# Earlier bf16 pre-conversion of expert weights: new unit selection, piecewise DRAM layout, split conversion semaphores, and earlier loads of the upper weight-ring slots

A Trainium2 kernel in raw Bass for eight cores, reviewed for correctness before it was run.

## The reference

~~~python
import numpy as np
import jax
import jax.numpy as jnp
def _softmax(x, axis=-1):
    return jax.nn.softmax(x, axis=axis)
def _gelu(x):
    return jax.nn.gelu(x, approximate=True)
def _silu(x):
    return jax.nn.silu(x)
def _sigmoid(x):
    return jax.nn.sigmoid(x)
def _layernorm(x, axis=-1, eps=1e-5):
    m = jnp.mean(x, axis=axis, keepdims=True)
    v = jnp.var(x, axis=axis, keepdims=True)
    return (x - m) / jnp.sqrt(v + eps)
def _scatter_add(tgt, idx, src, axis=0):
    return tgt.at[idx].add(src)
def _segment_sum(src, seg, n):
    return jax.ops.segment_sum(src, seg, n)
kernel_name = 'mk_seq_preln_d1_jaxref_1024_1388f6'
def setup_inputs(seed: int = 0):
    np.random.seed(seed)
    _w = jnp.asarray
    def _L0_attn_setup():
        import jax, jax.numpy as jnp
        import numpy as np
        HIDDEN = 1024
        B, S = (8, 2048)
        key = jax.random.key(seed)
        k_in, k_w, k_b = jax.random.split(key, 3)
        inputs = jax.random.normal(k_in, (B, S, HIDDEN), dtype=jnp.float32)
        Wq = jax.random.normal(k_w, (HIDDEN, HIDDEN), dtype=jnp.float32) / np.sqrt(HIDDEN)
        bq = jax.random.normal(k_b, (HIDDEN,), dtype=jnp.float32) * 0.01
        return {'inputs': inputs, 'Wq': Wq, 'bq': bq}
    _L0_attn_in = _L0_attn_setup()
    def _L0_ffn_setup():
        import jax, jax.numpy as jnp
        import numpy as np
        E = 32
        K = 4
        H = 1024
        I = 768
        ROUTED_SCALING_FACTOR = 1.0
        key = jax.random.key(seed)
        k0, k1, k2, k3, k4, k5 = jax.random.split(key, 6)
        return {'hidden_states': jax.random.normal(k0, (1, 2048, H), jnp.float32), 'gate_w': jax.random.normal(k1, (E, H), jnp.float32) * 0.02, 'w1': jax.random.normal(k2, (E, H, I), jnp.float32) * 0.02, 'w3': jax.random.normal(k3, (E, H, I), jnp.float32) * 0.02, 'w2': jax.random.normal(k4, (E, I, H), jnp.float32) * 0.02, 'e_bias': jax.random.normal(k5, (E,), jnp.float32) * 0.02}
    _L0_ffn_in = _L0_ffn_setup()
    _d = {
        "L0_attn_inputs": _L0_attn_in["inputs"],
        "L0_attn_Wq": _L0_attn_in["Wq"],
        "L0_attn_bq": _L0_attn_in["bq"],
        "L0_ffn_gate_w": _L0_ffn_in["gate_w"],
        "L0_ffn_w1": _L0_ffn_in["w1"],
        "L0_ffn_w3": _L0_ffn_in["w3"],
        "L0_ffn_w2": _L0_ffn_in["w2"],
        "L0_ffn_e_bias": _L0_ffn_in["e_bias"],
    }
    _x0 = _d["L0_attn_inputs"]
    _d["L0_attn_inputs"] = jax.random.normal(jax.random.fold_in(jax.random.key(seed), 1), (8, 2048, 1024), dtype=_x0.dtype)
    del _x0
    return _d
def reference(L0_attn_inputs, L0_attn_Wq, L0_attn_bq, L0_ffn_gate_w, L0_ffn_w1, L0_ffn_w3, L0_ffn_w2, L0_ffn_e_bias):
    def _L0_attn_ref(inputs, Wq, bq):
        import jax, jax.numpy as jnp
        import numpy as np
        HIDDEN = 1024
        B, S = (8, 2048)
        Q = jnp.einsum('bsh,hd->bsd', inputs, Wq) + bq
        K = Q
        V = Q
        scale = 1.0 / jnp.sqrt(jnp.float32(HIDDEN))
        scores = jnp.einsum('bqh,bkh->bqk', Q, K) * scale
        probs = jax.nn.softmax(scores, axis=-1)
        out = jnp.einsum('bqk,bkh->bqh', probs, V)
        return out
    def _L0_ffn_ref(hidden_states, gate_w, w1, w3, w2, e_bias):
        import jax, jax.numpy as jnp
        import numpy as np
        E = 32
        K = 4
        H = 1024
        I = 768
        ROUTED_SCALING_FACTOR = 1.0
        orig_shape = hidden_states.shape
        x = hidden_states.reshape(-1, orig_shape[-1])
        T = x.shape[0]
        router_logits = x @ gate_w.T
        scores = jax.nn.sigmoid(router_logits.astype(jnp.float32))
        _, topk_ids = jax.lax.top_k(scores + e_bias[None, :], K)
        topk_w = jnp.take_along_axis(scores, topk_ids, axis=1)
        topk_w = topk_w / jnp.sum(topk_w, axis=1, keepdims=True)
        combine = jnp.zeros((T, E), jnp.float32).at[jnp.arange(T)[:, None], topk_ids].add(topk_w)
        g = jnp.einsum('th,ehi->tei', x, w1)
        u = jnp.einsum('th,ehi->tei', x, w3)
        a = jax.nn.silu(g) * u * combine[:, :, None].astype(x.dtype)
        out = jnp.einsum('tei,eih->th', a, w2)
        out = out * ROUTED_SCALING_FACTOR
        return out.reshape(orig_shape)
    x = L0_attn_inputs
    x = x + _L0_attn_ref(_layernorm(x, axis=-1), L0_attn_Wq, L0_attn_bq)
    x = x + _L0_ffn_ref(_layernorm(x, axis=-1), L0_ffn_gate_w, L0_ffn_w1, L0_ffn_w3, L0_ffn_w2, L0_ffn_e_bias)
    return x
~~~

## The kernel before

This version passed the check below.

Parts that the change does not touch are left out, as marked.

~~~python
import numpy as np
import ml_dtypes
from contextlib import ExitStack
import concourse.bass as bass
import concourse.mybir as mybir
from concourse.bass_utils import run_bass_kernel_spmd
F32 = mybir.dt.float32
BF16 = mybir.dt.bfloat16
U32 = mybir.dt.uint32
I32 = mybir.dt.int32
AF = mybir.ActivationFunctionType
ALU = mybir.AluOpType
AX = mybir.AxisListType
T = 2048
NT = 16
H = 1024
NH = 8
E = 32
KTOP = 4
ID = 768
NI = 6
EPS = 1e-5
SCALE = 1.0 / 32.0
NB = 3
CAP = NB * 128
NCOL = NB * E
TROWS = T + CAP
UNIT = NH * ID
NP_UNITS = 7
NR_UNITS = 4
RING = NP_UNITS + NR_UNITS
XR = 4
CONV = tuple(range(RING + 3, 3 * E, 6))[:14]
MAGIC = 1597463007.0
class Prog:
    ENGINES = ("tensor", "vector", "scalar", "sync", "gpsimd")
    def __init__(self):
        self.ops = {e: [] for e in self.ENGINES}
        self.n = {}
        self.seen = {e: {} for e in self.ENGINES}
    def cnt(self, sem):
        return (sem, self.n.get(sem, 0))
    def put(self, eng, fn, waits=(), inc=None, by=1, branches=False):
        w = {}
        for tok in waits:
            if tok is None or tok[1] <= 0:
                continue
            s, v = tok
            if self.seen[eng].get(s, 0) >= v:
                continue
            w[s] = max(w.get(s, 0), v)
        for s, v in w.items():
            self.seen[eng][s] = v
        self.ops[eng].append((w, fn, inc, by, branches))
        if inc is None:
            return None
        self.n[inc] = self.n.get(inc, 0) + by
        return (inc, self.n[inc])
    def v(self, fn, *waits):
        return self.put("vector", fn, [self.cnt("V")] + list(waits), "V")
    def s(self, fn, *waits):
        return self.put("scalar", fn, [self.cnt("S")] + list(waits), "S")
    def t(self, fn, *waits):
        return self.put("tensor", fn, waits, "T")
    def g(self, fn, *waits):
        return self.put("gpsimd", fn, [self.cnt("G")] + list(waits), "G")
    def d(self, fn, sem, *waits, eng="sync"):
        return self.put(eng, fn, waits, sem, 16)
def free_ap(ap2d, dims):
    return bass.AP(ap2d.tensor, ap2d.offset, [list(ap2d.ap[0])] + [list(x) for x in dims])
def build_nc():
    nc = bass.Bass("TRN2", target_bir_lowering=False)
    xd = nc.dram_tensor("xd", [T, H], F32, kind="ExternalInput").ap()
    wqd = nc.dram_tensor("wqd", [128, NH * H], F32, kind="ExternalInput").ap()
    bqd = nc.dram_tensor("bqd", [128, H], F32, kind="ExternalInput").ap()
    gwd = nc.dram_tensor("gwd", [128, NH * E], F32, kind="ExternalInput").ap()
    ebd = nc.dram_tensor("ebd", [128, E], F32, kind="ExternalInput").ap()
    idfd = nc.dram_tensor("idfd", [128, 128], F32, kind="ExternalInput").ap()
    idbd = nc.dram_tensor("idbd", [128, 128], BF16, kind="ExternalInput").ap()
    ubd = nc.dram_tensor("ubd", [128, 128], BF16, kind="ExternalInput").ap()
    iod = nc.dram_tensor("iod", [128, E], U32, kind="ExternalInput").ap()
    tkd = nc.dram_tensor("tkd", [128, NT * KTOP * 2], U32, kind="ExternalInput").ap()
    mid = nc.dram_tensor("mid", [128, NCOL * 2], U32, kind="ExternalInput").ap()
    w1d = nc.dram_tensor("w1d", [E, 128, UNIT], F32, kind="ExternalInput").ap()
    w3d = nc.dram_tensor("w3d", [E, 128, UNIT], F32, kind="ExternalInput").ap()
    w2d = nc.dram_tensor("w2d", [E, 128, UNIT], F32, kind="ExternalInput").ap()
    outd = nc.dram_tensor("out", [TROWS, H], F32, kind="ExternalOutput").ap()
    xnd = nc.dram_tensor("xnd", [T, H], BF16, kind="Internal").ap()
    wcd = nc.dram_tensor("wcd", [len(CONV), 128, UNIT], BF16, kind="Internal").ap()
    mtd = nc.dram_tensor("mtd", [128 * 512, 2], U32, kind="Internal").ap()
# ... lines 91 to 94 left out
    with st:
        def sb(name, cols, dt, stack=st):
            return stack.enter_context(nc.sbuf_tensor(name, [128, cols], dt))
# ... lines 98 to 117 left out
        t_m = sb("t_m", 2 * 3 * E, BF16)
        wp = sb("wp", NP_UNITS * UNIT, BF16)
        qt = sb("qt", NH * T, BF16, att)
        vq = sb("vq", NT * H, BF16, att)
        xb = sb("xb", XR * H, F32, att)
        wq = sb("wq", NH * H, BF16, pha)
        lnf = sb("lnf", 2 * H, BF16, pha)
        lnt = sb("lnt", 2 * H, BF16, pha)
        bq = sb("bq", H, F32, pha)
        pha.close()
        pb = sb("pb", 2 * T, BF16, att)
        pt = sb("pt", 2 * T, BF16, att)
        x2t = sb("x2t", 2 * H, F32, att)
        xn = sb("xn", 2 * H, BF16, att)
        att.close()
        wr = sb("wr", NR_UNITS * UNIT, BF16)
        xg = sb("xg", 2 * NB * H, BF16)
        xgt = sb("xgt", 2 * NH * CAP, BF16)
        at = sb("at", 2 * NI * CAP, BF16)
        sil = sb("sil", 2 * CAP, BF16)
        yb = sb("yb", 6 * H, F32)
        pss = st.enter_context(nc.psum_tensor("pss", [128, 2048], F32))
        ptr = st.enter_context(nc.psum_tensor("ptr", [128, 1024], F32))
        pav = st.enter_context(nc.psum_tensor("pav", [128, 1024], F32))
        names = ["T", "S", "V", "G", "dV", "dC", "dI", "dB", "dW0", "dW1", "dMI", "dSC", "dML", "dY", "dG0", "dG1"]
        names += [f"dX{i}" for i in range(XR)] + [f"dO{i}" for i in range(XR)]
        names += ["dN0", "dN1"] + [f"dU{i}" for i in range(RING)]
        names += [f"dH{k}" for k in range(len(CONV))]
        sems = {n: st.enter_context(nc.semaphore(n)) for n in names}
        bounds = {}
        def bound(e, n):
            if n not in bounds:
                bounds[n] = e.to_reg(n)
            return bounds[n]
        def col(c0, n=1):
            return t_st[:, c0:c0 + n]
        C_MV = 0
        C_RSTD = 32
        C_NMR = 48
        C_BN = 64
        C_TMP = 88
        C_Z = 104
        C_NB = 108
        C_RCP = 112
        C_MX = 114
        def load_x(j, *waits):
            s = j % XR
            return p.d(lambda e: e.dma_start(out=xb[:, s * H:(s + 1) * H],
                                             in_=xd[j * 128:(j + 1) * 128, :]),
                       f"dX{s}", *waits)
        x_tok = {}
        x_tok[0] = load_x(0)
        t_id = p.d(lambda e: e.dma_start(out=c_idb[:, :], in_=idbd), "dI", eng="scalar")
        t_wq = {}
        for h in range(2):
            t_wq[h] = p.d(lambda e, h=h: e.dma_start(
                out=wq[:, h * NH * 512:(h + 1) * NH * 512],
                in_=wqd[:, h * NH * 512:(h + 1) * NH * 512]), f"dW{h}", eng="gpsimd")
        for j in range(1, XR):
            x_tok[j] = load_x(j)
        t_bq = p.d(lambda e: e.dma_start(out=bq[:, :], in_=bqd), "dB")
        mtv = mtd.rearrange("(q c) w -> q c w", q=128)
        rt_consts = ((c_idf, idfd), (c_ub, ubd), (c_gw, gwd), (c_eb, ebd), (c_io, iod), (t_tok, tkd))
        def routing_constants(*waits):
            for dst, src in rt_consts:
                p.d(lambda e, dst=dst, src=src: e.dma_start(out=dst[:, :], in_=src), "dC", *waits)
            return p.cnt("dC"), p.d(lambda e: e.dma_start(
                out=mtv[:, 0:NCOL, :], in_=mid.rearrange("q (c w) -> q c w", w=2)), "dMI")
        p.v(lambda e: e.memset(c_onf[:, :], 1.0))
        p.v(lambda e: e.memset(c_onb[:, :], 1.0))
        p.v(lambda e: e.memset(t_m[:, :], 0.0))
        p.v(lambda e: e.memset(c_eps[:, :], EPS))
        v_const = p.v(lambda e: e.memset(c_scl[:, :], SCALE))
        wsrc = (w1d, w3d, w2d)
        u_tok = {}
        def unit_ap(u, off, n):
            s = u % RING
            if s < NP_UNITS:
                return wp[:, s * UNIT + off:s * UNIT + off + n]
            s -= NP_UNITS
            return wr[:, s * UNIT + off:s * UNIT + off + n]
        def convert_unit(k, *waits):
            e_i, i = divmod(CONV[k], 3)
            p.d(lambda e: e.dma_start(out=wcd[k, :, :], in_=wsrc[i][e_i, :, :]), "dV", *waits,
                eng="gpsimd")
        def load_unit(u, *waits):
            if u in CONV:
                k = CONV.index(u)
                u_tok[u] = p.d(lambda e: e.dma_start(out=unit_ap(u, 0, UNIT), in_=wcd[k, :, :]),
                               f"dH{k}", p.cnt("dV"), *waits)
                return
            e_i, i = divmod(u, 3)
            u_tok[u] = p.d(lambda e: e.dma_start(out=unit_ap(u, 0, UNIT),
                                                 in_=wsrc[i][e_i, :, :]),
                           f"dU{u % RING}", *waits, eng="gpsimd")
        def bn(j, slot, *waits):
            a = xb[:, slot * H:(slot + 1) * H]
            b = C_BN + (j % 2) * 12
            p.v(lambda e: e.bn_stats(col(b, 6), a[:, 0:512]), *waits)
            p.v(lambda e: e.bn_stats(col(b + 6, 6), a[:, 512:1024]))
            return p.v(lambda e: e.bn_aggr(col(C_MV + 2 * j, 2), col(b, 12)))
        def rstd_work(j0, n):
            var = free_ap(t_st[:, C_MV + 2 * j0 + 1:C_MV + 2 * j0 + 2], [[2, n]])
            mean = free_ap(t_st[:, C_MV + 2 * j0:C_MV + 2 * j0 + 1], [[2, n]])
            r = col(C_RSTD + j0, n)
            nm = col(C_NMR + j0, n)
            vv = col(C_TMP, n)
            h = col(C_TMP + 4, n)
            q = col(C_TMP + 8, n)
            work = [
                lambda e: e.tensor_scalar_add(vv, var, EPS),
                lambda e: e.tensor_scalar(h.bitcast(I32), vv.bitcast(I32), 1, None,
                                          ALU.arith_shift_right),
# ... lines 231 to 250 left out
        tle_tok = {}
        q_tok = {}
        qe_tok = {}
        tq_tok = {}
# ... lines 255 to 264 left out
        def a_stats(tiles):
            for j in tiles:
                bn(j, j % XR, x_tok[j])
            j0, n = tiles[0], len(tiles)
            var = free_ap(t_st[:, C_MV + 2 * j0 + 1:C_MV + 2 * j0 + 2], [[2, n]])
            mean = free_ap(t_st[:, C_MV + 2 * j0:C_MV + 2 * j0 + 1], [[2, n]])
            s_sd = p.s(lambda e: e.activation(col(C_TMP, n), var, AF.Sqrt, bias=c_eps[:, :]),
                       p.cnt("V"))
            p.v(lambda e: e.reciprocal(col(C_RSTD + j0, n), col(C_TMP, n)), s_sd)
            v_r = p.v(lambda e: e.scalar_tensor_tensor(
                col(C_NMR + j0, n), mean, -1.0, col(C_RSTD + j0, n), ALU.mult, ALU.mult))
            for j in tiles:
# ... lines 277 to 281 left out
                if j + XR < NT:
                    x_tok[j + XR] = load_x(j + XR, ln_tok[j])
                    if j % 2 == 0:
                        load_unit(j // 2, x_tok[j + XR])
        def a_tl(j):
            b = j % 2
# ... lines 288 to 291 left out
            tle_tok[j] = p.s(lambda e: e.copy(lnt[:, b * H:(b + 1) * H], dst),
                             tl_tok[j], q_tok.get(j - 2))
        def a_q(j):
            b = j % 2
            def mm(e, h):
# ... lines 297 to 301 left out
                return ins
            p.put("tensor", lambda e: mm(e, 0), [tle_tok[j], t_wq[0], qe_tok.get(j - 2)])
            q_tok[j] = p.t(lambda e: mm(e, 1), t_wq[1])
            qe_tok[j] = p.v(lambda e: e.tensor_tensor(
                vq[:, j * H:(j + 1) * H], pss[:, b * 1024:(b + 1) * 1024], bq[:, :], ALU.add),
                q_tok[j], t_bq)
        def a_tq(j):
            b = j % 2
            dst = pav[:, b * 512:(b + 1) * 512].bitcast(BF16)
            tq_tok[j] = p.t(transposes(
                dst, lambda k: vq[:, j * H + k * 128:j * H + (k + 1) * 128], NH, c_idb[:, :]),
                qe_tok[j], tqe_tok.get(j - 2))
            tqe_tok[j] = p.s(lambda e: e.copy(
                fm(qt, j), dst.rearrange("p (c t) -> p c t", c=NH)), tq_tok[j])
        groups = [[0], [1], [2, 3], [4, 5], [6, 7], [8, 9], [10, 11], [12, 13], [14, 15]]
        ready = 0
        gi = 0
        while gi < 2:
            a_stats(groups[gi])
            gi += 1
        a_tl(0)
        for j in range(NT):
            if j + 1 < NT:
                a_tl(j + 1)
            if gi < len(groups) and groups[gi][0] <= j + 2:
                a_stats(groups[gi])
                gi += 1
            a_q(j)
            if j >= 1:
                a_tq(j - 1)
        a_tq(NT - 1)
        for u in range((NT - XR) // 2, NP_UNITS):
            load_unit(u, x_tok[NT - 1])
        tc_all, t_mi = routing_constants(ln_tok[NT - XR - 1])
        pha_v = p.cnt("V")
        pha_s = p.cnt("S")
        pha_t = p.cnt("T")
        tr_tok[-2] = tle_tok[NT - 2]
        tr_tok[-1] = tle_tok[NT - 1]
        def srep_mm(e):
            for c in range(NH):
                ins = e.matmul(pss[:, 0:E], c_onf[:, :], c_gw[:, c * E:(c + 1) * E],
                               start=(c == 0), stop=(c == NH - 1))
            return ins
        t_sr = p.t(srep_mm, v_const, tc_all, qe_tok[NT - 2])
        s_sr = p.s(lambda e: e.copy(c_srep[:, :], pss[:, 0:E]), t_sr)
        s_tok = {}
        max_tok = {}
        exp_tok = {}
        ptj_tok = {}
        pte_tok = {}
        av_tok = {}
        x2_tok = {}
        bn_tok = {}
        xj_tok = {}
        xe_tok = {}
        rt_tok = {}
# ... lines 359 to 365 left out
        def s_half(j, h):
# ... lines 367 to 374 left out
            w = [exp_tok[(j - 1, h)]] if j else [tqe_tok[NT - 1], s_sr, qe_tok[NT - 1]]
            s_tok[(j, h)] = p.t(mm, *w)
        def softmax(j):
            o = (j % 2) * 2
            for h in range(2):
                max_tok[(j, h)] = p.v(lambda e, h=h: e.tensor_reduce(
                    col(C_MX + o + h), pss[:, h * 1024:(h + 1) * 1024], AX.X, ALU.max,
                    negate=True),
                    s_tok[(j, h)], exp_tok.get((j - 2, 1)))
            v_nb = p.v(lambda e: e.scalar_tensor_tensor(
                col(C_NB + j % 2), col(C_MX + o), col(C_MX + o + 1), c_scl[:, :],
# ... lines 386 to 393 left out
        def p_transpose(j):
            for h in range(2):
# ... lines 396 to 401 left out
                tr_tok[k] = pte_tok[(j, h)] = p.s(lambda e, o=o, dst=dst: e.copy(
                    pt[:, o:o + 1024], dst), ptj_tok[(j, h)], av_tok.get((j - 2, 1)))
        def av_half(j, hh):
            def mm(e):
# ... lines 406 to 411 left out
            w = [pte_tok[(j, 1)], x2_tok.get((j - 1, hh)) if j else tqe_tok[NT - 1 - (1 - hh)]]
            av_tok[(j, hh)] = p.t(mm, *w)
        def x2_evict(j):
            s = j % XR
# ... lines 416 to 419 left out
            for hh in range(2):
                x2_tok[(j, hh)] = p.v(lambda e, hh=hh: e.scalar_tensor_tensor(
                    xb[:, s * H + hh * 512:s * H + (hh + 1) * 512],
                    pav[:, hh * 512:(hh + 1) * 512], col(C_RCP + j % 2),
                    xb[:, s * H + hh * 512:s * H + (hh + 1) * 512], ALU.mult, ALU.add),
                    av_tok[(j, hh)], xb_load[j])
            x2_tok[j] = x2_tok[(j, 1)]
            ost_tok[j] = p.d(lambda e: e.dma_start(
# ... lines 428 to 441 left out
        R_DEN = 256
# ... lines 443 to 463 left out
        def pair_work(g):
            j0 = 2 * g
            work = [lambda w=w: p.v(w) for w in rstd_work(j0, 2)]
            def norm():
                for j in (j0, j0 + 1):
                    s = j % XR
                    i = j % 2
                    nst = p.s(lambda e, s=s, i=i, j=j: e.activation(
                        xn[:, i * H:(i + 1) * H], xb[:, s * H:(s + 1) * H], AF.Identity,
                        bias=col(C_NMR + j), scale=col(C_RSTD + j)),
                        p.cnt("V"), nst_tok.get(j - 2), pha_t if g == 0 else None)
                    nst_tok[j] = p.d(lambda e, i=i, j=j: e.dma_start(
                        out=xnd[j * 128:(j + 1) * 128, :], in_=xn[:, i * H:(i + 1) * H]),
# ... lines 477 to 543 left out
                free_ap(tokw[:, 1:2], [[2, 8]]).rearrange("p (a o) -> p a o", o=1),
                rt(R_OP, 256).rearrange("p (a e) -> p a e", e=E), AX.X, ALU.add), tc_all))
            po = t_pos[:, j0 * E:(j0 + 2) * E]
            work.append(lambda: p.v(lambda e: e.tensor_tensor(op4, oh4, bk(po), ALU.mult),
                                    pe_tok[g]))
            ad = t_addr[:, j0 * KTOP:(j0 + 2) * KTOP]
            a1 = rt(R_OH, 8).bitcast(U32)
            a2 = rt(R_OH + 8, 8).bitcast(U32)
            work.append(lambda: p.v(lambda e: e.tensor_reduce(
                ad.rearrange("p (a o) -> p a o", o=1),
                rt(R_OP, 256).rearrange("p (a e) -> p a e", e=E), AX.X, ALU.add)))
            work.append(lambda: p.v(lambda e: e.tensor_scalar(
                a1, ad, 127, 9, ALU.bitwise_and, ALU.logical_shift_left)))
            work.append(lambda: p.v(lambda e: e.tensor_scalar(
                a2, ad, 7, 5, ALU.logical_shift_right, ALU.logical_shift_left)))
            work.append(lambda: p.v(lambda e: e.tensor_tensor(a1, a1, a2, ALU.bitwise_or)))
            def places():
                v = p.v(lambda e: e.tensor_tensor(
                    ad.rearrange("p (s k) -> p s k", s=2),
                    a1.rearrange("p (s k) -> p s k", s=2),
                    free_ap(idx[:, 0:1], [[8, 2], [1, KTOP]]), ALU.bitwise_or))
                if g == NT // 2 - 1:
                    att_t = av_tok[(NT - 1, 1)]
                    for u in range(NP_UNITS, RING - 2):
                        load_unit(u, att_t)
                    z_tok.append(p.g(lambda e: e.memset(xg[:, :].bitcast(F32), 0.0), att_t))
                for i in range(8):
                    c = j0 * KTOP + i
                    sc_list.append(p.d(lambda e, c=c: e.indirect_dma_start(
                        out=mtd[:, :],
                        out_offset=bass.IndirectOffsetOnAxis(ap=t_addr[:, c:c + 1], axis=0),
                        in_=t_tok[:, 2 * c:2 * c + 2], in_offset=None,
                        bounds_check=bound(e, 128 * 512 - 1), oob_is_err=True),
                        "dSC", v, t_mi, eng="gpsimd"))
            work.append(places)
            return work
        pending_pos = []
        z_tok = []
        def pos_mm():
            while pending_pos:
                g, k, o, mm, wtok, mt = pending_pos.pop(0)
                pos_tok[g] = p.t(mm, mt, wtok)
                tr_tok[k] = pe_tok[g] = p.s(lambda e, g=g, o=o: e.copy(
                    t_pos[:, 2 * g * E:(2 * g + 2) * E], ptr[:, o:o + 2 * E]), pos_tok[g])
        def pop_back(n):
            for _ in range(n):
                if back:
                    back.pop(0)()
        for j in range(XR):
            xb_load[j] = load_x(j, ln_tok[NT - 1 - (NT - 1 - j) % XR])
        for j in range(NT + 3):
            if j < NT:
                s_half(j, 0)
            if 2 <= j < NT + 2:
                x_half(j - 2, 0)
            if j < NT:
                s_half(j, 1)
            if 2 <= j < NT + 2:
                x_half(j - 2, 1)
            if j < NT:
                softmax(j)
            if j < len(CONV):
                convert_unit(j, s_tok[(j, 0)])
            if 2 <= j < NT + 2 and j % 2 == 1:
                router((j - 2) // 2)
            pop_back(11)
            if 1 <= j <= NT:
                av_half(j - 1, 0)
                av_half(j - 1, 1)
                x2_evict(j - 1)
            pos_mm()
            if j < NT:
                p_transpose(j)
            pop_back(11)
            pos_mm()
            if 2 <= j < NT + 2 and j % 2 == 0 and j - 1 < NT:
                back.extend(pair_work((j - 2) // 2))
        while back:
            pop_back(1)
            pos_mm()
        k_, b_, w_ = tr_bank()
        m_fin = t_m[:, 0:E]
        cn_t = p.t(lambda e: e.matmul(ptr[:, b_ * 512:b_ * 512 + E], c_onb[:, :], m_fin,
                                      start=True, stop=True), p.cnt("V"), w_)
        p.v(lambda e: e.tensor_reduce(col(C_MX), ptr[:, b_ * 512:b_ * 512 + E], AX.X, ALU.max),
            cn_t)
        v_cnt = p.v(lambda e: e.tensor_copy(t_cnt[:, :], ptr[:, b_ * 512:b_ * 512 + E]))
        v_ovf = tr_tok[k_] = p.v(lambda e: e.tensor_scalar(
            t_flag[:, :], col(C_MX), float(CAP), None, ALU.is_gt))
        end_v, end_s, end_t = p.cnt("V"), p.cnt("S"), p.cnt("T")
        g_z = z_tok[0]
        t_ml = p.d(lambda e: e.dma_start(
            out=t_meta[:, :].rearrange("q (c w) -> q c w", w=2), in_=mtv[:, 0:NCOL, :]),
            "dML", p.cnt("dSC"), t_mi)
        gu_tok = {}
        w2_tok = {}
# ... lines 640 to 647 left out
        ybank = {0: end_v, 1: end_v}
        n_tok = [p.cnt("dN0"), p.cnt("dN1")]
        o_tok = [p.cnt(f"dO{i}") for i in range(XR)]
        def gather(ei):
            if ei >= E:
                return
            for b in range(NB):
                o = ((ei % 2) * NB + b) * H
                c = b * E + ei
                ga_tok[ei] = p.d(lambda e, o=o, c=c: e.indirect_dma_start(
                    out=xg[:, o:o + H], out_offset=None, in_=xnd[:, :],
                    in_offset=bass.IndirectOffsetOnAxis(ap=t_meta[:, 2 * c:2 * c + 1], axis=0),
                    bounds_check=bound(e, T - 1), oob_is_err=False),
                    f"dG{ei % 2}", t_ml, g_z, tx_tok.get(ei - 2), *n_tok, eng="gpsimd")
        def tx(ei):
            if ei >= E:
# ... lines 664 to 677 left out
        def gu(ei):
            xo = (ei % 2) * NH * CAP
            ao = (ei % 2) * NI * CAP
            for ic in range(NI):
                gb, ub = ic % 2, 2 + ic % 2
                def mm(e, u, bnk, ic=ic):
# ... lines 684 to 691 left out
                tu = p.t(lambda e, mm=mm, ub=ub: mm(e, 3 * ei + 1, ub),
                         u_tok[3 * ei + 1], *bank[ub])
                n = ei * NI + ic
                so = (n % 2) * CAP
                sl_tok[n] = p.s(lambda e, so=so, gb=gb: e.activation(
# ... lines 697 to 704 left out
            gu_tok[ei] = tu
        def w2(ei):
            ao = (ei % 2) * NI * CAP
            for b in range(NB):
                yo = ((ei * NB + b) % 6) * H
                c = b * E + ei
                wcol = t_meta[:, 2 * c + 1:2 * c + 2].bitcast(F32)
                for hh in range(2):
                    def mm(e, b=b, hh=hh):
                        for ic in range(NI):
                            ins = e.matmul(pav[:, hh * 512:(hh + 1) * 512],
                                           at[:, ao + ic * CAP + b * 128:ao + ic * CAP + (b + 1) * 128],
                                           unit_ap(3 * ei + 2, ic * H + hh * 512, 512),
                                           start=(ic == 0), stop=(ic == NI - 1))
                        return ins
                    w2_tok[ei] = p.t(mm, a_tok[ei * NI + NI - 1], u_tok[3 * ei + 2], ybank[hh])
                    dst = yb[:, yo + hh * 512:yo + (hh + 1) * 512]
                    src = pav[:, hh * 512:(hh + 1) * 512]
                    if hh == 0:
                        ybank[0] = p.v(lambda e, dst=dst, src=src, wcol=wcol: e.tensor_scalar(
                            dst, src, wcol, None, ALU.mult), w2_tok[ei], t_ml, y_sc.get(ei - 2))
                    else:
                        ybank[1] = p.s(lambda e, dst=dst, src=src, wcol=wcol: e.activation(
                            dst, src, AF.Copy, scale=wcol), w2_tok[ei], t_ml, y_sc.get(ei - 2),
                            end_t, end_v)
                ye_tok[(ei, b)] = (ybank[0], ybank[1])
        def scatter(ei):
            prev = [y_sc[ei - 1]] if ei else o_tok
            for b in range(NB):
                yo = ((ei * NB + b) % 6) * H
                c = b * E + ei
                def add_rows(e, n, yo=yo, c=c):
                    return e.indirect_dma_start(
                        out=outd[:, :],
                        out_offset=bass.IndirectOffsetOnAxis(ap=t_meta[0:n, 2 * c:2 * c + 1],
                                                             axis=0),
                        in_=yb[0:n, yo:yo + H], in_offset=None,
                        bounds_check=bound(e, TROWS - 1), oob_is_err=True, compute_op=ALU.add)
                def add_last_rows(e, done, b=b, add_rows=add_rows):
                    e.reg_load(cnt_reg, t_cnt[0:1, ei:ei + 1])
                    with e.If_lt(cnt_reg, b * 128 + 33):
                        done(add_rows(e, 32))
                    with e.Else():
                        with e.If_lt(cnt_reg, b * 128 + 65):
                            done(add_rows(e, 64))
                        with e.Else():
                            with e.If_lt(cnt_reg, b * 128 + 97):
                                done(add_rows(e, 96))
                            with e.Else():
                                done(add_rows(e, 128))
                waits = [*ye_tok[(ei, b)], *prev]
                if b < NB - 1:
                    y_sc[ei] = p.d(lambda e, add_rows=add_rows: add_rows(e, 128), "dY", *waits,
                                   eng="gpsimd")
                else:
                    y_sc[ei] = p.put("gpsimd", add_last_rows, [*waits, v_cnt], "dY", 16,
                                     branches=True)
        gather(0)
        gather(1)
        for u in range(RING - 2, RING):
            load_unit(u)
        tx(0)
        for eng in Prog.ENGINES:
            p.put(eng, lambda e: e.reg_load(ovf_reg[e.engine], t_flag[0:1, 0:1]), [v_ovf])
        for ei in range(E):
            gu(ei)
            tx(ei + 1)
            w2(ei)
            us = [u for u in range(RING, 3 * E) if (u - RING) // 3 == ei]
            for u in us:
                if (u - RING) % 3 < 2:
                    load_unit(u, gu_tok[ei])
            if ei >= 1:
                scatter(ei - 1)
            gather(ei + 2)
            for u in us:
                if (u - RING) % 3 == 2:
                    load_unit(u, w2_tok[ei])
        scatter(E - 1)
        p.put("gpsimd", None, [p.cnt("dY")])
        ovf = nc.alloc_registers("ovf")
        cnt_reg = nc.gpsimd.alloc_register("cnt")
        ovf_reg = {h.engine: h for h in ovf.handles}
        with nc.allow_low_precision(reason="0/1 masks and counts to 16 are exact"), \
                nc.Block() as block:
            def runner(eng_name):
                def body(eng):
                    for w, fn, inc, by, branches in p.ops[eng_name]:
                        for s_name, v in sorted(w.items()):
                            eng.wait_ge(sems[s_name], v)
                        if fn is None:
                            continue
                        if branches:
                            fn(eng, lambda ins, inc=inc, by=by: ins.then_inc(sems[inc], by))
                            continue
                        ins = fn(eng)
                        if inc is not None:
                            ins.then_inc(sems[inc], by)
                return body
            block.tensor(runner("tensor"))
            block.vector(runner("vector"))
            block.scalar(runner("scalar"))
            block.sync(runner("sync"))
            block.gpsimd(runner("gpsimd"))
        fsems = [st.enter_context(nc.semaphore(n)) for n in ("fT", "fS", "fV", "fD")]
        ft, fs, fv, fd = fsems
# ... lines 811 to 815 left out
        with nc.If_ne(ovf, 0):
# ... lines 817 to 821 left out
            with nc.Fori(0, E) as ei:
                for i in range(3):
                    wf = wr[:, 0:2 * UNIT].bitcast(F32)
                    nc.sync.dma_start(out=wf, in_=wsrc[i][bass.ds(ei, 1), :, :]).then_inc(fd, 16)
                    nc.vector.wait_ge(fd, 16)
                    nc.vector.tensor_copy(wp[:, i * UNIT:(i + 1) * UNIT], wf).then_inc(fv, 1)
                    nc.vector.wait_ge(fv, 1)
                    level()
                with nc.Fori(0, NT) as j:
                    rows = bass.ds(j * 128, 128)
                    nc.sync.dma_start(out=xg[:, 0:H], in_=xnd[rows, :]).then_inc(fd, 16)
                    nc.sync.dma_start(out=yb[:, 0:H], in_=outd[rows, :]).then_inc(fd, 16)
                    tp = ptr[:, 0:512].bitcast(BF16)
                    nc.tensor.wait_ge(fd, 32)
                    transposes(tp, lambda c: xg[:, c * 128:(c + 1) * 128], NH,
                               c_idb[:, :])(nc.tensor).then_inc(ft, 1)
                    nc.scalar.wait_ge(ft, 1)
                    nc.scalar.copy(xgt[:, 0:H], tp).then_inc(fs, 1)
                    nc.tensor.wait_ge(fs, 1)
                    for i in range(2):
                        for ic in range(NI):
                            for c in range(NH):
                                ins = nc.tensor.matmul(
                                    pss[:, i * 1024 + ic * 128:i * 1024 + (ic + 1) * 128],
                                    wp[:, i * UNIT + c * ID + ic * 128:
                                       i * UNIT + c * ID + (ic + 1) * 128],
                                    xgt[:, c * 128:(c + 1) * 128],
                                    start=(c == 0), stop=(c == NH - 1))
# ... lines 850 to 853 left out
                    nc.vector.tensor_tensor(at[:, 0:ID], sil[:, 0:ID], pss[:, 1024:1024 + ID],
                                            ALU.mult).then_inc(fv, 1)
                    nc.tensor.wait_ge(fv, 1)
                    for hh in range(2):
                        for ic in range(NI):
                            ins = nc.tensor.matmul(
                                pav[:, hh * 512:(hh + 1) * 512], at[:, ic * 128:(ic + 1) * 128],
                                wp[:, 2 * UNIT + ic * H + hh * 512:
                                   2 * UNIT + ic * H + (hh + 1) * 512],
                                start=(ic == 0), stop=(ic == NI - 1))
                    ins.then_inc(ft, 1)
                    nc.vector.wait_ge(ft, 3)
                    nc.vector.scalar_tensor_tensor(
                        yb[:, 0:H], pav[:, :], t_c[:, bass.ds(j * E + ei, 1)], yb[:, 0:H],
                        ALU.mult, ALU.add).then_inc(fv, 1)
                    nc.sync.wait_ge(fv, 2)
                    nc.sync.dma_start(out=outd[rows, :], in_=yb[:, 0:H]).then_inc(fd, 16)
                    nc.sync.wait_ge(fd, 48)
                    level()
        nc.end_ifs()
    return nc
_NC_CACHE = {}
def get_nc():
    if "nc" not in _NC_CACHE:
        _NC_CACHE["nc"] = build_nc()
    return _NC_CACHE["nc"]
def make_shared(Wq, bq, gate_w, w1, w3, w2, e_bias):
    f = np.float32
    def chunks(a, n):
        return np.ascontiguousarray(
            np.asarray(a, f).reshape(n, 128, -1).transpose(1, 0, 2)).reshape(128, -1)
    def expert_chunks(a, n):
        a = np.asarray(a, f)
        return np.ascontiguousarray(
            a.reshape(E, n, 128, a.shape[-1]).transpose(0, 2, 1, 3)).reshape(E, 128, UNIT)
    tok = np.zeros((128, NT, KTOP, 2), np.uint32)
    tok[..., 0] = (np.arange(128)[:, None, None] + 128 * np.arange(NT)[None, :, None])
    mi = np.zeros((128, NB, E, 2), np.uint32)
    mi[..., 0] = T + np.arange(128)[:, None, None] + 128 * np.arange(NB)[None, :, None]
    return {
        "wqd": np.ascontiguousarray(
            chunks(Wq, NH).reshape(128, NH, 2, 512).transpose(0, 2, 1, 3)).reshape(128, -1),
        "bqd": np.ascontiguousarray(np.broadcast_to(np.asarray(bq, f).reshape(1, H), (128, H))),
        "gwd": chunks(np.asarray(gate_w, f).T, NH),
        "ebd": np.ascontiguousarray(np.broadcast_to(np.asarray(e_bias, f).reshape(1, E), (128, E))),
        "idfd": np.eye(128, dtype=f),
        "idbd": np.eye(128, dtype=ml_dtypes.bfloat16),
        "ubd": np.triu(np.ones((128, 128), f), 1).astype(ml_dtypes.bfloat16),
        "iod": np.ascontiguousarray(np.broadcast_to(np.arange(E, dtype=np.uint32), (128, E))),
        "tkd": tok.reshape(128, -1),
        "mid": mi.reshape(128, -1),
        "w1d": expert_chunks(w1, NH),
        "w3d": expert_chunks(w3, NH),
        "w2d": expert_chunks(w2, NI),
    }
def kernel(L0_attn_inputs, L0_attn_Wq, L0_attn_bq, L0_ffn_gate_w,
           L0_ffn_w1, L0_ffn_w3, L0_ffn_w2, L0_ffn_e_bias):
    x = np.asarray(L0_attn_inputs, np.float32)
    B = x.shape[0]
    nc = get_nc()
    shared = make_shared(L0_attn_Wq, L0_attn_bq, L0_ffn_gate_w,
                         L0_ffn_w1, L0_ffn_w3, L0_ffn_w2, L0_ffn_e_bias)
    in_maps = [{"xd": np.ascontiguousarray(x[b]), **shared} for b in range(B)]
    res = run_bass_kernel_spmd(nc, in_maps, core_ids=list(range(B)))
    outs = [r["out"][:T, :] for r in res.results]
    return np.stack(outs).astype(np.float32)
~~~

## The change

The change pre-converts the four units that first fill the upper ring slots (7 to 10) to bf16 in DRAM, along with eleven later units. These four can then be loaded as plain bf16 copies from the sync queue as soon as the last attention matmul is done. The host stores each converted unit as six blocks of 128 rows by 1024 elements, and the conversion DMA reads them back through a three-level access pattern in 4 KiB runs. Conversions start at the end of the projection phase. Each load waits only for its own conversion, through two alternating semaphores `dV0` and `dV1`, instead of for all conversions.

~~~diff
--- before.py
+++ after.py
@@ -29,9 +29,10 @@
 NP_UNITS = 7
 NR_UNITS = 4
 RING = NP_UNITS + NR_UNITS
 XR = 4
-CONV = tuple(range(RING + 3, 3 * E, 6))[:14]
+CONV = tuple(range(NP_UNITS, RING)) + tuple(range(RING + 3, 3 * E, 6))[:11]
+PIECE = 1024
 MAGIC = 1597463007.0
 class Prog:
     ENGINES = ("tensor", "vector", "scalar", "sync", "gpsimd")
     def __init__(self):
@@ -138,9 +139,9 @@
         yb = sb("yb", 6 * H, F32)
         pss = st.enter_context(nc.psum_tensor("pss", [128, 2048], F32))
         ptr = st.enter_context(nc.psum_tensor("ptr", [128, 1024], F32))
         pav = st.enter_context(nc.psum_tensor("pav", [128, 1024], F32))
-        names = ["T", "S", "V", "G", "dV", "dC", "dI", "dB", "dW0", "dW1", "dMI", "dSC", "dML", "dY", "dG0", "dG1"]
+        names = ["T", "S", "V", "G", "dV0", "dV1", "dC", "dI", "dB", "dW0", "dW1", "dMI", "dSC", "dML", "dY", "dG0", "dG1"]
         names += [f"dX{i}" for i in range(XR)] + [f"dO{i}" for i in range(XR)]
         names += ["dN0", "dN1"] + [f"dU{i}" for i in range(RING)]
         names += [f"dH{k}" for k in range(len(CONV))]
         sems = {n: st.enter_context(nc.semaphore(n)) for n in names}
@@ -189,23 +190,28 @@
         p.v(lambda e: e.memset(c_eps[:, :], EPS))
         v_const = p.v(lambda e: e.memset(c_scl[:, :], SCALE))
         wsrc = (w1d, w3d, w2d)
         u_tok = {}
+        cv_tok = {}
         def unit_ap(u, off, n):
             s = u % RING
             if s < NP_UNITS:
                 return wp[:, s * UNIT + off:s * UNIT + off + n]
             s -= NP_UNITS
             return wr[:, s * UNIT + off:s * UNIT + off + n]
         def convert_unit(k, *waits):
             e_i, i = divmod(CONV[k], 3)
-            p.d(lambda e: e.dma_start(out=wcd[k, :, :], in_=wsrc[i][e_i, :, :]), "dV", *waits,
-                eng="gpsimd")
+            src = wsrc[i][e_i, :, :]
+            pieces = bass.AP(src.tensor, src.offset,
+                             [[PIECE, 128], [128 * PIECE, UNIT // PIECE], [1, PIECE]])
+            cv_tok[k] = p.d(lambda e: e.dma_start(
+                out=wcd[k, :, :].rearrange("p (c n) -> p c n", n=PIECE), in_=pieces),
+                f"dV{k % 2}", *waits, eng="gpsimd")
         def load_unit(u, *waits):
             if u in CONV:
                 k = CONV.index(u)
                 u_tok[u] = p.d(lambda e: e.dma_start(out=unit_ap(u, 0, UNIT), in_=wcd[k, :, :]),
-                               f"dH{k}", p.cnt("dV"), *waits)
+                               f"dH{k}", cv_tok[k], *waits)
                 return
             e_i, i = divmod(u, 3)
             u_tok[u] = p.d(lambda e: e.dma_start(out=unit_ap(u, 0, UNIT),
                                                  in_=wsrc[i][e_i, :, :]),
@@ -331,8 +337,10 @@
                 a_tq(j - 1)
         a_tq(NT - 1)
         for u in range((NT - XR) // 2, NP_UNITS):
             load_unit(u, x_tok[NT - 1])
+        convert_unit(0, q_tok[NT - 4], x_tok[NT - 1])
+        convert_unit(1, q_tok[NT - 2])
         tc_all, t_mi = routing_constants(ln_tok[NT - XR - 1])
         pha_v = p.cnt("V")
         pha_s = p.cnt("S")
         pha_t = p.cnt("T")
@@ -563,10 +571,8 @@
                     a1.rearrange("p (s k) -> p s k", s=2),
                     free_ap(idx[:, 0:1], [[8, 2], [1, KTOP]]), ALU.bitwise_or))
                 if g == NT // 2 - 1:
                     att_t = av_tok[(NT - 1, 1)]
-                    for u in range(NP_UNITS, RING - 2):
-                        load_unit(u, att_t)
                     z_tok.append(p.g(lambda e: e.memset(xg[:, :].bitcast(F32), 0.0), att_t))
                 for i in range(8):
                     c = j0 * KTOP + i
                     sc_list.append(p.d(lambda e, c=c: e.indirect_dma_start(
@@ -601,17 +607,20 @@
             if 2 <= j < NT + 2:
                 x_half(j - 2, 1)
             if j < NT:
                 softmax(j)
-            if j < len(CONV):
-                convert_unit(j, s_tok[(j, 0)])
+            if j + 2 < len(CONV):
+                convert_unit(j + 2, s_tok[(j, 0)])
             if 2 <= j < NT + 2 and j % 2 == 1:
                 router((j - 2) // 2)
             pop_back(11)
             if 1 <= j <= NT:
                 av_half(j - 1, 0)
                 av_half(j - 1, 1)
                 x2_evict(j - 1)
+            if j == NT:
+                for u in range(NP_UNITS, RING):
+                    load_unit(u, av_tok[(NT - 1, 1)])
             pos_mm()
             if j < NT:
                 p_transpose(j)
             pop_back(11)
@@ -760,10 +769,8 @@
                     y_sc[ei] = p.put("gpsimd", add_last_rows, [*waits, v_cnt], "dY", 16,
                                      branches=True)
         gather(0)
         gather(1)
-        for u in range(RING - 2, RING):
-            load_unit(u)
         tx(0)
         for eng in Prog.ENGINES:
             p.put(eng, lambda e: e.reg_load(ovf_reg[e.engine], t_flag[0:1, 0:1]), [v_ovf])
         for ei in range(E):
@@ -885,8 +892,12 @@
     def expert_chunks(a, n):
         a = np.asarray(a, f)
         return np.ascontiguousarray(
             a.reshape(E, n, 128, a.shape[-1]).transpose(0, 2, 1, 3)).reshape(E, 128, UNIT)
+    w1, w3, w2 = expert_chunks(w1, NH), expert_chunks(w3, NH), expert_chunks(w2, NI)
+    for u in CONV:
+        w = (w1, w3, w2)[u % 3][u // 3]
+        w[:] = w.reshape(128, UNIT // PIECE, PIECE).transpose(1, 0, 2).reshape(128, UNIT)
     tok = np.zeros((128, NT, KTOP, 2), np.uint32)
     tok[..., 0] = (np.arange(128)[:, None, None] + 128 * np.arange(NT)[None, :, None])
     mi = np.zeros((128, NB, E, 2), np.uint32)
     mi[..., 0] = T + np.arange(128)[:, None, None] + 128 * np.arange(NB)[None, :, None]
@@ -901,11 +912,11 @@
         "ubd": np.triu(np.ones((128, 128), f), 1).astype(ml_dtypes.bfloat16),
         "iod": np.ascontiguousarray(np.broadcast_to(np.arange(E, dtype=np.uint32), (128, E))),
         "tkd": tok.reshape(128, -1),
         "mid": mi.reshape(128, -1),
-        "w1d": expert_chunks(w1, NH),
-        "w3d": expert_chunks(w3, NH),
-        "w2d": expert_chunks(w2, NI),
+        "w1d": w1,
+        "w3d": w3,
+        "w2d": w2,
     }
 def kernel(L0_attn_inputs, L0_attn_Wq, L0_attn_bq, L0_ffn_gate_w,
            L0_ffn_w1, L0_ffn_w3, L0_ffn_w2, L0_ffn_e_bias):
     x = np.asarray(L0_attn_inputs, np.float32)
~~~

## The check

The check is the build for the chip, then a run in the instruction-level simulator with its race detector on. The run must end, and the outputs must be finite and agree with the reference within bounds. The ways it can end:

A. it passes
B. a data race: two accesses to the same memory (SBUF, PSUM or DRAM) that nothing orders, a PSUM bank conflict among them
C. a semaphore race: a wait that different increments can meet, or an increment or clear that is not ordered with a wait and can change what the wait sees
D. deadlock or hang: instructions wait on each other for ever, whether the build finds the cycle, the simulator stops, or the run times out
E. NaN or inf turns up in an output or on the way
F. wrong values: finite, but they differ from the reference by more than the check allows
G. a read of memory that was never written or still holds another tile's data, or an access out of bounds
H. the build refuses the kernel: no space, an operand or instruction that the hardware rules do not allow, or a check of the builder such as low-precision accumulation
I. the chip stops the program with an error

## The review, before the run

**Unit lists and indices.** `CONV` is now (7, 8, 9, 10, 14, 20, …, 74), 15 entries. `convert_unit(0…1)` runs after the projection phase. `convert_unit(j + 2, …)` runs for j = 0…12, which gives k = 2…14. Every `cv_tok[k]` exists before its `load_unit`. `wcd` and `dH{k}` are sized from `len(CONV)`. Safe.

**Layout.** The host writes `[c][p][n]` with c < 6, p < 128, n < 1024. The device reads `[[1024,128],[131072,6],[1,1024]]` and writes `p (c n)`. Element c·131072 + p·1024 + n is the original `w[p, c*1024+n]`. The right-hand side of `w[:] = …` is a copy, because the transposed view cannot be reshaped in place. The tuple order (w1, w3, w2) matches `wsrc`. The cast stays on the gpsimd queue, where casting is allowed. Safe.

**Overflow fallback.** `in_=wsrc[i][bass.ds(ei, 1), :, :]` still assumes the natural layout, so it would read permuted weights for the 15 converted units. It runs only when an expert has more than CAP = 384 tokens, against a mean of 256. This is a real latent fault, but it probably stays dormant on the given inputs.

**SBUF reuse.** `wr` takes 49152 bytes over `qt` (32768) and the first 16384 bytes of `vq`. The last readers of both are PE matmuls, ending with `av_half(15, 1)`. The new loads wait on `av_tok[(NT - 1, 1)]`, which covers slots 9 and 10 as well as 7 and 8. Vector and scalar writes to these buffers come before the PE reads. Safe.

**Ring reuse.** Units 18 to 21 overwrite slots 7 to 10 after `gu_tok` or `w2_tok`, which follow the PE's wait on `dH0…dH3`. Safe.

**Deadlock.** Every wait uses a token emitted earlier in one global order. The sync loads at j = 16 need conversions 0…3, which gpsimd reaches before any routing scatter. Safe.

**Conversion semaphores.** This is the place that deserves the least trust. Before, each converted load waited on `p.cnt("dV")`. All 14 conversions were already emitted, so that was the full count of 224, and completion order did not matter.

Now the token is partial. `dV0` collects k = 0, 2, …, 14, eight increments of 16 for a total of 128. `dV1` collects seven, for 112. On the sync queue the waits are:
- load(7): `dV0 >= 16`
- load(8): `dV1 >= 16`
- load(9): `dV0 >= 32`
- load(10): `dV1 >= 32`
- later loads: 48, 64 and so on

For `dV0 >= 16` to mean that conversion 0 has landed, conversion 2 must not start before conversion 0 completes. Conversion 2 waits only on `s_tok[(0, 0)]`, a PE count. Neither `convert_unit` nor any other gpsimd operation waits on `dV0` or on `cv_tok[k - 2]`. Two attention tiles of spacing make overlap unlikely in time, but nothing orders the two completions.

Sharing the gpsimd queue does not close this. The Trainium skill's page "DMA: Bandwidth & Descriptors" says that a transfer's 16 increments come from engines that finish independently. It adds that two transfers in flight on one semaphore can jointly satisfy a wait meant for the first. `dV0 >= 16` can therefore be met by conversion 2, or by a mix, and with a mix `wcd[0]` may be unfinished.

The other parity pairs here do have the missing edge. `gather` waits `tx_tok.get(ei - 2)` before it reuses `dG{ei % 2}`, and the `dN` stores follow `nst_tok.get(j - 2)`. `dW0/dW1`, `dX{s}` and `dH{k}` give each transfer in flight its own semaphore. `dC` and `dSC` are waited on only at full count. `dV0/dV1` is the only case with partial waits and unordered increments.

If the detector takes one queue's completions as ordered, the version passes.

**Numerics.** Units 7 to 10 get the same fp32 to bf16 cast as before, only through DRAM. No change.

Chances: A 0.36, B 0.05, C 0.47, D 0.01, E 0.01, F 0.06, G 0.01, H 0.02, I 0.01.

Forecast: C.

## The result

The version failed with a semaphore race.

~~~text
SemaphoreRace: SP (I-12315) waits for semaphore $104 dV0 >= 16, which can be met by Pool (I-12384) (incremented it to 16) and also by Pool (I-12451) (incremented it to 128): on hardware the wait may pass after either.
~~~

## The repair

A later version passed the same check. Against the failing version:

~~~diff
--- before.py
+++ after.py
@@ -26,18 +26,19 @@
 NCOL = NB * E
 TROWS = T + CAP
 UNIT = NH * ID
 NP_UNITS = 7
 NR_UNITS = 4
 RING = NP_UNITS + NR_UNITS
 XR = 4
 CONV = tuple(range(NP_UNITS, RING)) + tuple(range(RING + 3, 3 * E, 6))[:11]
 PIECE = 1024
+NPC = UNIT // PIECE
 MAGIC = 1597463007.0
 class Prog:
     ENGINES = ("tensor", "vector", "scalar", "sync", "gpsimd")
     def __init__(self):
         self.ops = {e: [] for e in self.ENGINES}
         self.n = {}
         self.seen = {e: {} for e in self.ENGINES}
     def cnt(self, sem):
         return (sem, self.n.get(sem, 0))
@@ -76,21 +77,21 @@
     bqd = nc.dram_tensor("bqd", [128, H], F32, kind="ExternalInput").ap()
     gwd = nc.dram_tensor("gwd", [128, NH * E], F32, kind="ExternalInput").ap()
     ebd = nc.dram_tensor("ebd", [128, E], F32, kind="ExternalInput").ap()
     idfd = nc.dram_tensor("idfd", [128, 128], F32, kind="ExternalInput").ap()
     idbd = nc.dram_tensor("idbd", [128, 128], BF16, kind="ExternalInput").ap()
     ubd = nc.dram_tensor("ubd", [128, 128], BF16, kind="ExternalInput").ap()
     iod = nc.dram_tensor("iod", [128, E], U32, kind="ExternalInput").ap()
     tkd = nc.dram_tensor("tkd", [128, NT * KTOP * 2], U32, kind="ExternalInput").ap()
     mid = nc.dram_tensor("mid", [128, NCOL * 2], U32, kind="ExternalInput").ap()
-    w1d = nc.dram_tensor("w1d", [E, 128, UNIT], F32, kind="ExternalInput").ap()
-    w3d = nc.dram_tensor("w3d", [E, 128, UNIT], F32, kind="ExternalInput").ap()
-    w2d = nc.dram_tensor("w2d", [E, 128, UNIT], F32, kind="ExternalInput").ap()
+    w1d = nc.dram_tensor("w1d", [E, NPC, 128, PIECE], F32, kind="ExternalInput").ap()
+    w3d = nc.dram_tensor("w3d", [E, NPC, 128, PIECE], F32, kind="ExternalInput").ap()
+    w2d = nc.dram_tensor("w2d", [E, NPC, 128, PIECE], F32, kind="ExternalInput").ap()
     outd = nc.dram_tensor("out", [TROWS, H], F32, kind="ExternalOutput").ap()
     xnd = nc.dram_tensor("xnd", [T, H], BF16, kind="Internal").ap()
     wcd = nc.dram_tensor("wcd", [len(CONV), 128, UNIT], BF16, kind="Internal").ap()
     mtd = nc.dram_tensor("mtd", [128 * 512, 2], U32, kind="Internal").ap()
     p = Prog()
     st = ExitStack()
     att = ExitStack()
     pha = ExitStack()
     with st:
@@ -134,19 +135,19 @@
         wr = sb("wr", NR_UNITS * UNIT, BF16)
         xg = sb("xg", 2 * NB * H, BF16)
         xgt = sb("xgt", 2 * NH * CAP, BF16)
         at = sb("at", 2 * NI * CAP, BF16)
         sil = sb("sil", 2 * CAP, BF16)
         yb = sb("yb", 6 * H, F32)
         pss = st.enter_context(nc.psum_tensor("pss", [128, 2048], F32))
         ptr = st.enter_context(nc.psum_tensor("ptr", [128, 1024], F32))
         pav = st.enter_context(nc.psum_tensor("pav", [128, 1024], F32))
-        names = ["T", "S", "V", "G", "dV0", "dV1", "dC", "dI", "dB", "dW0", "dW1", "dMI", "dSC", "dML", "dY", "dG0", "dG1"]
+        names = ["T", "S", "V", "G", "dV", "dC", "dI", "dB", "dW0", "dW1", "dMI", "dSC", "dML", "dY", "dG0", "dG1"]
         names += [f"dX{i}" for i in range(XR)] + [f"dO{i}" for i in range(XR)]
         names += ["dN0", "dN1"] + [f"dU{i}" for i in range(RING)]
         names += [f"dH{k}" for k in range(len(CONV))]
         sems = {n: st.enter_context(nc.semaphore(n)) for n in names}
         bounds = {}
         def bound(e, n):
             if n not in bounds:
                 bounds[n] = e.to_reg(n)
             return bounds[n]
@@ -185,42 +186,39 @@
             return p.cnt("dC"), p.d(lambda e: e.dma_start(
                 out=mtv[:, 0:NCOL, :], in_=mid.rearrange("q (c w) -> q c w", w=2)), "dMI")
         p.v(lambda e: e.memset(c_onf[:, :], 1.0))
         p.v(lambda e: e.memset(c_onb[:, :], 1.0))
         p.v(lambda e: e.memset(t_m[:, :], 0.0))
         p.v(lambda e: e.memset(c_eps[:, :], EPS))
         v_const = p.v(lambda e: e.memset(c_scl[:, :], SCALE))
         wsrc = (w1d, w3d, w2d)
         u_tok = {}
-        cv_tok = {}
         def unit_ap(u, off, n):
             s = u % RING
             if s < NP_UNITS:
                 return wp[:, s * UNIT + off:s * UNIT + off + n]
             s -= NP_UNITS
             return wr[:, s * UNIT + off:s * UNIT + off + n]
         def convert_unit(k, *waits):
             e_i, i = divmod(CONV[k], 3)
-            src = wsrc[i][e_i, :, :]
-            pieces = bass.AP(src.tensor, src.offset,
-                             [[PIECE, 128], [128 * PIECE, UNIT // PIECE], [1, PIECE]])
-            cv_tok[k] = p.d(lambda e: e.dma_start(
-                out=wcd[k, :, :].rearrange("p (c n) -> p c n", n=PIECE), in_=pieces),
-                f"dV{k % 2}", *waits, eng="gpsimd")
+            p.d(lambda e: e.dma_start(out=wcd[k, :, :].rearrange("p (c n) -> p c n", n=PIECE),
+                                      in_=wsrc[i][e_i, :, :, :].rearrange("c p n -> p c n")),
+                "dV", *waits, eng="gpsimd")
         def load_unit(u, *waits):
             if u in CONV:
                 k = CONV.index(u)
                 u_tok[u] = p.d(lambda e: e.dma_start(out=unit_ap(u, 0, UNIT), in_=wcd[k, :, :]),
-                               f"dH{k}", cv_tok[k], *waits)
+                               f"dH{k}", p.cnt("dV"), *waits)
                 return
             e_i, i = divmod(u, 3)
-            u_tok[u] = p.d(lambda e: e.dma_start(out=unit_ap(u, 0, UNIT),
-                                                 in_=wsrc[i][e_i, :, :]),
+            u_tok[u] = p.d(lambda e: e.dma_start(
+                out=unit_ap(u, 0, UNIT).rearrange("p (c n) -> p c n", n=PIECE),
+                in_=wsrc[i][e_i, :, :, :].rearrange("c p n -> p c n")),
                            f"dU{u % RING}", *waits, eng="gpsimd")
         def bn(j, slot, *waits):
             a = xb[:, slot * H:(slot + 1) * H]
             b = C_BN + (j % 2) * 12
             p.v(lambda e: e.bn_stats(col(b, 6), a[:, 0:512]), *waits)
             p.v(lambda e: e.bn_stats(col(b + 6, 6), a[:, 512:1024]))
             return p.v(lambda e: e.bn_aggr(col(C_MV + 2 * j, 2), col(b, 12)))
         def rstd_work(j0, n):
             var = free_ap(t_st[:, C_MV + 2 * j0 + 1:C_MV + 2 * j0 + 2], [[2, n]])
@@ -823,19 +821,22 @@
         with nc.If_ne(ovf, 0):
             nc.all_engine_barrier()
             nc.vector.scalar_tensor_tensor(t_c[:, :], t_pos[:, :], CAP - 0.5, t_c[:, :],
                                            ALU.is_gt, ALU.mult).then_inc(fv, 1)
             nc.vector.wait_ge(fv, 1)
             level()
             with nc.Fori(0, E) as ei:
                 for i in range(3):
                     wf = wr[:, 0:2 * UNIT].bitcast(F32)
-                    nc.sync.dma_start(out=wf, in_=wsrc[i][bass.ds(ei, 1), :, :]).then_inc(fd, 16)
+                    nc.sync.dma_start(
+                        out=wf.rearrange("p (c n) -> p c n", n=PIECE),
+                        in_=wsrc[i][bass.ds(ei, 1), :, :, :].rearrange("e c p n -> p (e c) n")
+                    ).then_inc(fd, 16)
                     nc.vector.wait_ge(fd, 16)
                     nc.vector.tensor_copy(wp[:, i * UNIT:(i + 1) * UNIT], wf).then_inc(fv, 1)
                     nc.vector.wait_ge(fv, 1)
                     level()
                 with nc.Fori(0, NT) as j:
                     rows = bass.ds(j * 128, 128)
                     nc.sync.dma_start(out=xg[:, 0:H], in_=xnd[rows, :]).then_inc(fd, 16)
                     nc.sync.dma_start(out=yb[:, 0:H], in_=outd[rows, :]).then_inc(fd, 16)
                     tp = ptr[:, 0:512].bitcast(BF16)
@@ -885,43 +886,39 @@
         _NC_CACHE["nc"] = build_nc()
     return _NC_CACHE["nc"]
 def make_shared(Wq, bq, gate_w, w1, w3, w2, e_bias):
     f = np.float32
     def chunks(a, n):
         return np.ascontiguousarray(
             np.asarray(a, f).reshape(n, 128, -1).transpose(1, 0, 2)).reshape(128, -1)
     def expert_chunks(a, n):
         a = np.asarray(a, f)
-        return np.ascontiguousarray(
-            a.reshape(E, n, 128, a.shape[-1]).transpose(0, 2, 1, 3)).reshape(E, 128, UNIT)
-    w1, w3, w2 = expert_chunks(w1, NH), expert_chunks(w3, NH), expert_chunks(w2, NI)
-    for u in CONV:
-        w = (w1, w3, w2)[u % 3][u // 3]
-        w[:] = w.reshape(128, UNIT // PIECE, PIECE).transpose(1, 0, 2).reshape(128, UNIT)
+        a = a.reshape(E, n, 128, a.shape[-1]).transpose(0, 2, 1, 3).reshape(E, 128, NPC, PIECE)
+        return np.ascontiguousarray(a.transpose(0, 2, 1, 3))
     tok = np.zeros((128, NT, KTOP, 2), np.uint32)
     tok[..., 0] = (np.arange(128)[:, None, None] + 128 * np.arange(NT)[None, :, None])
     mi = np.zeros((128, NB, E, 2), np.uint32)
     mi[..., 0] = T + np.arange(128)[:, None, None] + 128 * np.arange(NB)[None, :, None]
     return {
         "wqd": np.ascontiguousarray(
             chunks(Wq, NH).reshape(128, NH, 2, 512).transpose(0, 2, 1, 3)).reshape(128, -1),
         "bqd": np.ascontiguousarray(np.broadcast_to(np.asarray(bq, f).reshape(1, H), (128, H))),
         "gwd": chunks(np.asarray(gate_w, f).T, NH),
         "ebd": np.ascontiguousarray(np.broadcast_to(np.asarray(e_bias, f).reshape(1, E), (128, E))),
         "idfd": np.eye(128, dtype=f),
         "idbd": np.eye(128, dtype=ml_dtypes.bfloat16),
         "ubd": np.triu(np.ones((128, 128), f), 1).astype(ml_dtypes.bfloat16),
         "iod": np.ascontiguousarray(np.broadcast_to(np.arange(E, dtype=np.uint32), (128, E))),
         "tkd": tok.reshape(128, -1),
         "mid": mi.reshape(128, -1),
-        "w1d": w1,
-        "w3d": w3,
-        "w2d": w2,
+        "w1d": expert_chunks(w1, NH),
+        "w3d": expert_chunks(w3, NH),
+        "w2d": expert_chunks(w2, NI),
     }
 def kernel(L0_attn_inputs, L0_attn_Wq, L0_attn_bq, L0_ffn_gate_w,
            L0_ffn_w1, L0_ffn_w3, L0_ffn_w2, L0_ffn_e_bias):
     x = np.asarray(L0_attn_inputs, np.float32)
     B = x.shape[0]
     nc = get_nc()
     shared = make_shared(L0_attn_Wq, L0_attn_bq, L0_ffn_gate_w,
                          L0_ffn_w1, L0_ffn_w3, L0_ffn_w2, L0_ffn_e_bias)
     in_maps = [{"xd": np.ascontiguousarray(x[b]), **shared} for b in range(B)]
~~~

## Which parts matter

Each of these was run through the same check:

- only the part of the repair at lines 35 to 35 (from `MAGIC = 1597463007.0`) of the failing version: failed with a semaphore race, as before
- only the part of the repair at lines 832 to 832 (from `nc.sync.dma_start(out=wf, in_=wsrc[i][bass.ds(ei, 1), :, :]).then_inc(`) of the failing version: was refused by the build ("IndexError: too many indices for AP: access pattern is 3-dimensional, but 4 were indexed /   line 927, in kernel: nc = get_nc() /   line 888, in get_nc: _NC_CACHE["nc"] = build_nc()")
- the repair without its part at lines 194 to 194 (from `cv_tok = {}`) of the failing version: passed the check
- the repair without its part at lines 832 to 832 (from `nc.sync.dma_start(out=wf, in_=wsrc[i][bass.ds(ei, 1), :, :]).then_inc(`) of the failing version: passed the check

## Why

**The fault.** `convert_unit` increments `f"dV{k % 2}"`, and `load_unit` waits on `cv_tok[k]`, the running count just after conversion k. `dV0` collects conversions 0, 2, 4, …, 14: eight increments of 16, so 16 up to 128. Only the load of unit 7 (k = 0) waits for `dV0 >= 16`, on the sync queue. That is the wait in the message. The increment "to 16" is conversion 0, and the one "to 128" is the eighth, conversion 14.

The wait is meant to say that `wcd[0]` has been written. It says so only if no later conversion can add to `dV0` before conversion 0 has completed. Nothing provides that:
- Conversion 2 waits on `s_tok[(0, 0)]`, and conversion 14 on `s_tok[(12, 0)]`. Both are PE counts.
- No gpsimd operation waits on `dV0`, `dV1` or an earlier `cv_tok`.
- The load also waits on `av_tok[(NT - 1, 1)]`, a later point on the PE than any `s_tok` that releases a conversion. All eight increments may have happened by the time SP waits, and none is held back until SP has passed.

So the wait cannot tell whose increments met it, which is what the tool reports. The same reasoning covers the partial waits on `dV0` and `dV1` of the other loads recorded at j = 16, those of units 8 to 10; the tool printed only one.

**What removes it.** Three edits belong together: one `dV` in `names`, `"dV"` as the semaphore of `convert_unit`, and `p.cnt("dV")` in `load_unit`. The last call is `convert_unit(j + 2, …)` at j = 12, so all 15 conversions are recorded when the loads are recorded at j = 16. The count is 15 × 16 = 240. That value is reached only when every increment has arrived, so completion order no longer matters. Later loads on sync need no new wait, because `put` has already seen 240.

This is a cure, not a silencing. The version before the change used the same rule, with 14 × 16 = 224. The price is that unit 7's load now waits for all fifteen conversions.

**What has nothing to do with it.**
- `NPC` alone left the race as it was.
- The repair passed without removing `cv_tok = {}`, which is then an unused dictionary.
- The repair also passed without its fallback edit. That edit alone was refused, because the weight tensors were still three-dimensional.
- The four-dimensional weight tensors and the rearranged loads keep one DMA and one increment per conversion. By reading, they do not bear on the race. They make the layout uniform, and together with the fallback edit the overflow fallback no longer reads permuted weights for converted units.

**Not settled.** No run applies the three semaphore edits alone. Other cures, by reading, would be a wait on `cv_tok.get(k - 2)` in `convert_unit`, or one semaphore per conversion; both are not run. Since the repair passed without its fallback edit, the check does not appear to exercise the fallback layout.

## On a chip

It could do harm: the Trainium skill's page "DMA: Bandwidth & Descriptors" says that a transfer's engines finish independently and that two transfers in flight on one semaphore can together meet a wait meant for the first, with stale data seen on trn2. Here the load would then copy an unfinished part of `wcd` as weights. By the code, unit 7's load comes only after the last attention matmul, long after conversion 0 may start, so the bad timing looks unlikely; no chip run is shown.

## The review in hindsight

The review was right, and named the semaphore, the wait and the missing edge. The deciding step was to compare the old wait with the new one: `p.cnt("dV")` had been the full count, 224, while "Now the token is partial". It then looked for the edge that would excuse a partial wait and found that no gpsimd operation waits on `dV0` or on `cv_tok[k - 2]`, whereas `gather` does wait on `tx_tok.get(ei - 2)`.

One detail was loose. "Two attention tiles of spacing make overlap unlikely in time" does not hold for the pair it discusses. Conversion 0 is released by `q_tok[NT - 4]` and `x_tok[NT - 1]`, and conversion 2 by `s_tok[(0, 0)]`, so what lies between them on the PE is the end of the projection phase, `srep_mm` and the first score half, not two attention tiles.

It named conversion 2, or a mix, as the rival, which is a valid example; the tool named the increment to 128, conversion 14. Any later even conversion is equally unordered, and the load's own wait on `av_tok[(NT - 1, 1)]` shows that all of them may be done by then.

By reading, the layout was rightly judged safe on the main path; no output of the failing version is shown. The permuted fallback was rightly called latent, and the repair rewrites that path too.

## What to carry to other kernels

When a wait on a shared DMA semaphore changes from the full count to a running count, check that each later increment is held back until the earlier transfer is known to be complete. One issuing queue, or alternation between two semaphores, does not give that order. Look for a wait on the full count, a separate semaphore for each transfer in flight, or an issuer that waits on the earlier transfer before it uses the semaphore again, and check whichever is there against every increment of that semaphore.
